# A change to a kernel

A Trainium2 kernel in raw Bass. Each change is traced through the code before it is run; then its result is given, and at the end why.

## The inputs

The reference program's inputs, by name, type and shape:

~~~text
x: float32 [2, 1024, 256]
ctx_1024: float32 [2, 64, 256]
mask_Bx1x1xS2_ff0: float32 [2, 1, 1, 64]
L0_attn_fwd_norm: float32 [256]
L0_attn_fwd_inproj: float32 [1024, 256]
L0_attn_fwd_convw: float32 [512, 4]
L0_attn_fwd_convb: float32 [512]
L0_attn_fwd_xproj: float32 [96, 512]
L0_attn_fwd_dtw: float32 [512, 64]
L0_attn_fwd_dtb: float32 [512]
L0_attn_fwd_Alog: float32 [512, 16]
L0_attn_fwd_Dp: float32 [512]
L0_attn_fwd_outproj: float32 [256, 512]
L0_attn_bwd_norm: float32 [256]
L0_attn_bwd_inproj: float32 [1024, 256]
L0_attn_bwd_convw: float32 [512, 4]
L0_attn_bwd_convb: float32 [512]
L0_attn_bwd_xproj: float32 [96, 512]
L0_attn_bwd_dtw: float32 [512, 64]
L0_attn_bwd_dtb: float32 [512]
L0_attn_bwd_Alog: float32 [512, 16]
L0_attn_bwd_Dp: float32 [512]
L0_attn_bwd_outproj: float32 [256, 512]
L0_attn_normf: float32 [256]
L0_xattn_Wq: float32 [256, 256]
L0_xattn_Wk: float32 [256, 256]
L0_xattn_Wv: float32 [256, 256]
L0_xattn_Wo: float32 [256, 256]
L0_ffn_ln1_g: float32 [256]
L0_ffn_ln1_b: float32 [256]
L0_ffn_ln2_g: float32 [256]
L0_ffn_ln2_b: float32 [256]
L0_ffn_w_qkv: float32 [256, 768]
L0_ffn_w_o: float32 [256, 256]
L0_ffn_w_gate: float32 [256, 8]
L0_ffn_w1: float32 [8, 256, 1024]
L0_ffn_b1: float32 [8, 1024]
L0_ffn_w2: float32 [8, 1024, 256]
L0_ffn_b2: float32 [8, 256]
L1_attn_norm_w: float32 [256]
L1_attn_in_proj_w: float32 [1024, 256]
L1_attn_conv_w: float32 [512, 1, 4]
L1_attn_conv_b: float32 [512]
L1_attn_x_proj_w: float32 [48, 512]
L1_attn_dt_proj_w: float32 [512, 16]
L1_attn_dt_proj_b: float32 [512]
L1_attn_A_log: float32 [512, 16]
L1_attn_D: float32 [512]
L1_attn_out_proj_w: float32 [256, 512]
L1_xattn_Wq: float32 [256, 256]
L1_xattn_bq: float32 [256]
L1_xattn_Wk: float32 [256, 256]
L1_xattn_bk: float32 [256]
L1_xattn_Wv: float32 [256, 256]
L1_xattn_bv: float32 [256]
L1_xattn_Wo: float32 [256, 256]
L1_xattn_bo: float32 [256]
L1_ffn_cn_w1: float32 [256, 256]
L1_ffn_cn_b1: float32 [256]
L1_ffn_cn_w2: float32 [256, 128]
L1_ffn_cn_b2: float32 [128]
L1_ffn_cn_w3: float32 [128, 64]
L1_ffn_cn_b3: float32 [64]
L1_ffn_cn_w4: float32 [64, 1]
L1_ffn_cn_b4: float32 [1]
L1_ffn_gc_w1: float32 [256, 128]
L1_ffn_gc_b1: float32 [128]
L1_ffn_gc_w2: float32 [128, 64]
L1_ffn_gc_b2: float32 [64]
L1_ffn_gc_w3: float32 [64, 1]
L1_ffn_gc_b3: float32 [1]
L1_ffn_adaptive_range: float32 [1]
~~~

## The kernel

This version passes the check below. Parts that the changes do not touch are left out, as marked.

~~~python
from contextlib import ExitStack
import concourse.bass as bass
from concourse import mybir
F32 = mybir.dt.float32
BF16 = mybir.dt.bfloat16
ACT = mybir.ActivationFunctionType
ALU = mybir.AluOpType
AX = mybir.AxisListType
P = 128
B, S, D = 2, 1024, 256
T = B * S
KD = D // P
CH = 512
NCH = T // CH
BCH = S // CH
EI = 512
EB = EI // P
NS = 16
# ... lines 19 to 24 left out
        self.nc, self.ctx, self.dram = nc, ctx, dram
# ... lines 26 to 29 left out
class Scope:
    def __init__(self, core):
        self.core, self.stack = core, ExitStack()
        self.sems, self.ends = [], False
    def __enter__(self):
        self.stack.__enter__()
# ... lines 36 to 38 left out
    def __exit__(self, *what):
        self.stack.__exit__(*what)
        core = self.core
        if self.ends:
            for sem in core.cleared:
                core.nc.release_semaphore(sem)
            core.cleared = []
        for sem in self.sems:
            core.nc.gpsimd.sem_clear(sem)
        core.cleared += self.sems
    def sb(self, name, shape, dt=F32):
        return self.stack.enter_context(self.core.nc.sbuf_tensor(self.tag + name, shape, dt))
    def psum(self, name, shape, dt=F32):
        return self.stack.enter_context(self.core.nc.psum_tensor(self.tag + name, shape, dt))
    def sem(self, name):
        self.sems.append(self.core.nc.alloc_semaphore(self.tag + name))
        return self.sems[-1]
    def gather_sem(self, name):
        return self.core.nc.alloc_semaphore(self.tag + name)
    def block(self):
        self.ends = True
        return self.stack.enter_context(self.core.nc.Block())
def tok(c, n=1):
    return bass.ds(c * CH, n * CH)
def start(core, consts):
    nc = core.nc
    with core.scope() as s:
# ... lines 66 to 74 left out
        def _(dve):
# ... lines 76 to 80 left out
            dve.tensor_copy(consts["identb"][:], ident[:])
        @block.gpsimd
        def _(pool):
            pool.memset(ident[:], 0.0).then_inc(cleared, 1)
            pool.wait_ge(cleared, 1)
            pool.affine_select(out=ident[:], in_=ident[:], compare_op=ALU.not_equal, fill=1.0,
                               base=0, pattern=[[-1, P]], channel_multiplier=1).then_inc(made, 1)
def norm(core, consts, src, dst, center, weight=None, bias=None, add_to=None, prefetch=()):
    with core.scope() as s:
        psum = s.psum("stat", [P, 2 * NCH, CH])
        square = s.sb("square", [P, KD, T])
# ... lines 92 to 115 left out
        def _(pool):
# ... lines 117 to 122 left out
            for c in range(NCH):
# ... lines 124 to 126 left out
                elif center:
# ... lines 128 to 160 left out
        def _(act):
# ... lines 162 to 170 left out
            for c in range(NCH):
                act.wait_ge(log_ready, c + 1)
                act.activation(rstd[:, c, :], rstd[:, c, :], ACT.Exp, scale=-0.5).then_inc(rstd_ready, 1)
UNITS = EB * NS
SCANS, TERMS, PRODUCTS = 4, 3, 4
LENT = [i < 3 * NS and i % 4 == 2 for i in range(UNITS)]
def lent(units):
    return units // UNITS * sum(LENT) + sum(LENT[:units % UNITS])
def own(units):
    return units - lent(units)
def mixers(core, consts, xn, res, x, runs, post, source=None):
    dram = core.dram
# ... lines 183 to 186 left out
    with core.scope() as s:
# ... lines 188 to 212 left out
        state = s.sb("state", [P, UNITS])
# ... lines 214 to 260 left out
        def bank(w):
# ... lines 262 to 273 left out
        def _(sp):
# ... lines 275 to 300 left out
            for g in range(NC):
# ... lines 302 to 316 left out
                if g + 1 < NC:
                    for n in range(0, NS, 2):
                        sp.wait_ge(product_ready, own((g + 1) * UNITS - NS + n + 2))
                        spread(g + 1, n)
        @block.tensor
        def _(pe):
# ... lines 323 to 336 left out
            def in_x(g, m, k):
# ... lines 338 to 344 left out
                mm = pe.matmul(bank(w), w_in[:, k, m * P:(m + 1) * P], tokens(xn, k, g), start=(k == 0), stop=(k == KD - 1))
                if k == KD - 1:
                    mm.then_inc(work_ready[w % 2], 1)
            def conv(g, m, j):
# ... lines 349 to 353 left out
                mm = pe.matmul(bank(w), taps[:, m * TAPS + j, :], pad[:, m, j:j + CH], start=(j == 0), stop=(j == TAPS - 1))
                if j == TAPS - 1:
                    mm.then_inc(work_ready[w % 2], 1)
            def in_z(g, m, k):
# ... lines 358 to 361 left out
                mm = pe.matmul(bank(w), w_in[:, k, EI + m * P:EI + (m + 1) * P], tokens(xn, k, g),
# ... lines 363 to 365 left out
            def rows(g, k):
# ... lines 367 to 375 left out
                mm = pe.matmul(bank(w)[0:XD], w_x[:, k, :], u[:, g % 2, k, :], start=(k == 0), stop=(k == EB - 1))
                if k == EB - 1:
                    mm.then_inc(work_ready[w % 2], 1)
            def steps_of(g, m):
# ... lines 380 to 384 left out
                pe.matmul(bank(w), w_dt[:, m * P:(m + 1) * P], xd[0:steps, :], start=True, stop=True)\
                  .then_inc(work_ready[w % 2], 1)
            def total(g, i):
                unit = g * UNITS + i
# ... lines 389 to 391 left out
                elif n == 0:
# ... lines 393 to 399 left out
            def out(g, m, k):
# ... lines 401 to 405 left out
                mm = pe.matmul(bank(w), w_out[:, k, m * P:(m + 1) * P], dx[:, g % 2, k, :], start=(k == 0), stop=(k == EB - 1))
                if k == EB - 1:
                    mm.then_inc(work_ready[w % 2], 1)
            def var(g, k):
# ... lines 410 to 413 left out
                mm = pe.matmul(bank(w), consts["ones"][:], square[g % 2][:, k, :], start=(k == 0), stop=(k == KD - 1))
# ... lines 415 to 437 left out
            for g in range(NC):
                for i in range(UNITS):
# ... lines 440 to 461 left out
        def _(dve):
            def scan(g, i):
                unit = g * UNITS + i
                begin = 0.0 if CHUNKS[g][2] == 0 else state[:, i:i + 1]
                if CHUNKS[g][2] and i == 0:
                    dve.wait_ge(kept, (g + 1) // 2 * (UNITS // 2))
                    dve.wait_ge(kept_lent, (g + 1) // 2 * sum(LENT))
# ... lines 469 to 475 left out
            def keep(g, i):
                unit = g * UNITS + i
# ... lines 478 to 483 left out
            def weigh(unit):
                n = unit % NS
                dve.wait_ge(scanned, unit + 1)
                if unit % UNITS < NS:
                    dve.wait_ge(row_loaded[n // 2], 16 * (unit // UNITS + 1))
# ... lines 489 to 506 left out
            def add_res(g, m):
# ... lines 508 to 512 left out
                dve.tensor_tensor(y[g % 2][:, m, :], bank(w), tokens(res, m, g), ALU.add).then_inc(work_free[w % 2], 1)
# ... lines 514 to 529 left out
            for g in range(NC):
                for i in range(UNITS):
                    unit = g * UNITS + i
# ... lines 533 to 537 left out
                    if unit and not LENT[(unit - 1) % UNITS]:
# ... lines 539 to 549 left out
            weigh(NC * UNITS - 1)
# ... lines 551 to 557 left out
        def _(act):
# ... lines 559 to 563 left out
            def rms_of(c):
# ... lines 565 to 570 left out
                act.activation(rms_rstd[c % 2], rms_rstd[c % 2], ACT.Exp, scale=-0.5).then_inc(rms_rstd_ready, 1)
            def ln_of(c):
# ... lines 573 to 576 left out
                act.activation(ln_rstd[c % 2], ln_rstd[c % 2], ACT.Exp, scale=-0.5).then_inc(ln_rstd_ready, 1)
            def silu_conv(m):
                w = tile["conv", 0, m]
                act.wait_ge(work_ready[w % 2], w // 2 + 1)
                act.activation(u[:, 0, m, :], bank(w), ACT.Silu, bias=cols[0][:, 0, m:m + 1])\
                   .then_inc(work_free[w % 2], 1)
            def store_x(g, m):
# ... lines 584 to 587 left out
                act.activation(pad[:, m, TAPS - 1:TAPS - 1 + CH], bank(w), ACT.Copy).then_inc(work_free[w % 2], 1)
            def store_conv(g, m):
# ... lines 590 to 593 left out
                act.activation(u[:, g % 2, m, :], bank(w), ACT.Identity, bias=cols[CHUNKS[g][0]][:, 0, m:m + 1])\
# ... lines 595 to 599 left out
            def store_gate(g, m):
# ... lines 601 to 604 left out
                act.activation(gate[:, m, :], bank(w), ACT.Copy).then_inc(work_free[w % 2], 1)
# ... lines 606 to 609 left out
            def store_rows(g):
# ... lines 611 to 614 left out
                act.activation(xd[:], bank(w)[0:XD], ACT.Copy).then_inc(work_free[w % 2], 1)
            def store_steps(g, m):
                w, bias = tile["dt", g, m], cols[CHUNKS[g][0]][:, 1, m:m + 1]
                act.wait_ge(work_ready[w % 2], w // 2 + 1)
                act.activation(dt[:, g % 2, m, :], bank(w), ACT.Abs, bias=bias)
                act.activation(relu[:, m, :], bank(w), ACT.Relu, bias=bias).then_inc(work_free[w % 2], 1)
            def soft_exp(g):
                for w in (tile["dt", g, EB - 2], tile["dt", g, EB - 1]):
                    act.wait_ge(work_free[w % 2], w // 2 + 1)
                act.activation(dt[:, g % 2, :, :], dt[:, g % 2, :, :], ACT.Exp, scale=-1.0).then_inc(soft_step, 1)
# ... lines 625 to 632 left out
            def log_var(g):
                w = tile["var", g, 0]
                act.wait_ge(work_ready[w % 2], w // 2 + 1)
                act.activation(rstd[g % 2], bank(w), ACT.Ln, bias=consts["eps"][:, 0:1]).then_inc(work_free[w % 2], 1)
            def exp_var(g):
                w = tile["var", g, 0]
                act.wait_ge(work_free[w % 2], w // 2 + 1)
                act.activation(rstd[g % 2], rstd[g % 2], ACT.Exp, scale=-0.5).then_inc(rstd_ready, 1)
            def decay(g, i):
                unit = g * UNITS + i
                if i % NS == 0:
                    act.wait_ge(dt_ready, unit // NS + 1)
                if unit >= SCANS and LENT[(unit - SCANS) % UNITS]:
                    act.wait_ge(scanned, unit - SCANS + 1)
                elif unit >= SCANS:
                    act.wait_ge(product_ready, own(unit - SCANS + 1))
                act.activation(psum[:, unit % SCANS, :], dt[:, g % 2, i // NS, :], ACT.Exp,
# ... lines 650 to 657 left out
            for r in range(len(runs)):
                act.activation(a_neg[r][:], a_neg[r][:], ACT.Exp).then_inc(a_ready, 1)
# ... lines 660 to 678 left out
            for g in range(NC):
                for i in range(UNITS):
# ... lines 681 to 715 left out
        def _(pool):
# ... lines 717 to 736 left out
            def times_u(g, e):
                if g >= 2 and e < KD:
                    pool.wait_ge(x_added, KD * (g - 1))
                elif g >= 2 and post is not None:
                    pool.wait_ge(normed, KD * (g - 1))
                elif g >= 2:
# ... lines 743 to 757 left out
            def term(g, i):
                unit = g * UNITS + i
# ... lines 760 to 768 left out
            def weigh_lent(unit):
                i = unit % UNITS
# ... lines 771 to 773 left out
                if CHUNKS[unit // UNITS][2] + 1 < BCH:
# ... lines 775 to 784 left out
            for g in range(NC):
                for i in range(UNITS):
                    if g == 0 and i in (12, 18):
                        scale_res(KD + (i - 12) // 6)
                    if i >= TERMS and LENT[i - TERMS]:
                        weigh_lent(g * UNITS + i - TERMS)
# ... lines 791 to 811 left out
H = 16
HD = D // H
SK = 64
QT = S // P
HB = P // HD
PAIRS = H // 2
def cross_attention(core, consts, name, x, causal):
    dram = core.dram
    with core.scope() as s:
# ... lines 821 to 825 left out
        h = s.sb("h", [P, KD, T])
        q = s.sb("q", [P, KD, T])
# ... lines 828 to 839 left out
        probs = s.sb("probs", [P, KD, HH, CH])
        rden = s.sb("rden", [P, KD, CH])
        banks = s.psum("banks", [P, 8, CH])
        SC, GB = 0, 4
        if causal:
            late_f = s.sb("late_f", [P, SK + P])
            late = s.sb("late", [P, SK + P], BF16)
# ... lines 847 to 865 left out
        scored, maxed, spread_ready = s.sem("scored"), s.sem("maxed"), s.sem("spread_ready")
# ... lines 867 to 872 left out
        TILES = CH // P
# ... lines 874 to 880 left out
        def _(sp):
# ... lines 882 to 891 left out
            if not causal:
# ... lines 893 to 896 left out
        def _(pe):
# ... lines 898 to 937 left out
            def project(c):
# ... lines 939 to 943 left out
                elif c >= 2:
# ... lines 945 to 950 left out
            def rows(c, i):
                b, n = c // BCH, c * TILES + i
# ... lines 953 to 962 left out
                late_here = causal and c % BCH == 0 and i == 0
                for hb in range(KD):
                    bank = banks[:, SC + 2 * (i % 2) + hb, :]
                    mm = pe.matmul(bank, q[:, hb, n * P:(n + 1) * P], kd[:, b, hb, :, :],
                                   start=True, stop=causal and not late_here)
                    if late_here:
                        pe.wait_ge(mask_ready, 1)
                        mm = pe.matmul(bank, consts["identb"][:], late[:, 0:SK].unsqueeze(1).to_broadcast([P, HB, SK]),
                                       start=False, stop=True)
                    if not causal:
# ... lines 973 to 975 left out
                        mm = pe.matmul(bank, ones3[:], maskb[:, b, :].unsqueeze(1).to_broadcast([3, HB, SK]),
                                       start=False, stop=True)
                mm.then_inc(scored, 1)
            def turn(c):
                pe.wait_ge(spread_ready, TILES * (c + 1))
# ... lines 981 to 984 left out
                for i in range(TILES):
# ... lines 986 to 988 left out
            def shift(c, k):
                b = c // BCH
                for r in range(HH):
                    if k == 0:
                        if r % 2 == 0:
                            pe.wait_ge(maxed, TILES * c + 3 + r // 2)
                    elif r % 2 == 0:
# ... lines 996 to 998 left out
                if causal and c % BCH == 0:
                    for r in range(HH):
                        pe.matmul(banks[:, SC + r, 0:P], consts["identb"][:], late[:, SK:SK + P], start=False, stop=False,
                                  skip_group_check=True)
# ... lines 1003 to 1011 left out
            def mix(c, k):
                b = c // BCH
                to, sums = mix_banks(k)
                if k == 0 and c:
                    pe.wait_ge(added, KD * c)
                elif k == 0:
# ... lines 1018 to 1021 left out
                for r in range(HH):
                    mm = pe.matmul(banks[r * VW:(r + 1) * VW, to, :],
                                   vd[:, b, k * HH + r, :, :].rearrange("p j e -> p (j e)"), probs[:, k, r, :],
# ... lines 1025 to 1028 left out
                elif k == 1:
                    pe.wait_ge(den_log, 2 * c)
                for r in range(HH):
                    mm = pe.matmul(banks[r * VW:(r + 1) * VW, sums, :], ones_pair[:].rearrange("p j e -> p (j e)"),
                                   probs[:, k, r, :], start=True, stop=True)
# ... lines 1034 to 1072 left out
        def _(dve):
# ... lines 1074 to 1083 left out
            def maxima(c, i):
                n = c * TILES + i
                dve.wait_ge(scored, n + 1)
# ... lines 1087 to 1089 left out
                dve.tensor_reduce(nmax[:, i % 2, :], banks[:, u:u + 2, :].rearrange("p c (h s) -> p (c h) s", s=SK),
                                  AX.X, ALU.max, negate=True).then_inc(maxed, 1)
# ... lines 1092 to 1105 left out
            if not causal:
# ... lines 1107 to 1109 left out
            dve.wait_ge(mask_loaded, 16 if causal else 32)
            if causal:
                dve.tensor_copy(late[:], late_f[:]).then_inc(mask_ready, 1)
# ... lines 1113 to 1160 left out
        def _(act):
# ... lines 1162 to 1171 left out
            def exp_var(c):
                act.wait_ge(log_ready, c + 1)
                act.activation(rstd[:, c % 2, :], rstd[:, c % 2, :], ACT.Exp, scale=-0.5).then_inc(rstd_ready, 1)
# ... lines 1175 to 1184 left out
            def exp_scores(c, k):
                b = c // BCH
                for half in range(2):
# ... lines 1188 to 1191 left out
                    to = probs[:, k, 2 * half:2 * half + 2, :]
                    if causal:
                        act.activation(to, scores, ACT.Exp, scale=HD ** -0.5).then_inc(probs_ready, 1)
                    else:
                        act.activation(to, scores, ACT.Exp, scale=HD ** -0.5, bias=key_cols[:, b:b + 1])\
                           .then_inc(probs_ready, 1)
            def invert(c, k):
# ... lines 1199 to 1203 left out
                act.activation(rden[:, k, :], rden[:, k, :], ACT.Exp, scale=-1.0).then_inc(den_ready, 1)
            if causal:
                act.dma_start(late_f[:], dram["late"]).then_inc(mask_loaded, 16)
# ... lines 1207 to 1222 left out
            if not causal:
# ... lines 1224 to 1238 left out
        def _(pool):
# ... lines 1240 to 1249 left out
            def spread_max(c, i):
                n = c * TILES + i
# ... lines 1252 to 1272 left out
                    scale(c + 2)
HH = 4
PARTS = 3
QPARTS, KPARTS = (0, 0, 0, 1, 1, 2), (0, 1, 2, 0, 1, 0)
STACK = len(QPARTS) * HD
# ... lines 1278 to 1283 stand in the diff
def self_attention(core, consts, x, h, res, lns, zero):
    dram = core.dram
    with core.scope() as s:
# ... lines 1287 to 1294 stand in the diff
        stack_q = s.sb("stack_q", [STACK + PARTS, SLOTS, HH, S], BF16)
        stack_k = s.sb("stack_k", [STACK + PARTS, SLOTS, HH, S], BF16)
        umax = s.sb("umax", [P, 2, HH, QT])
# ... lines 1298 to 1304 stand in the diff
        square = probs[:, 0:HH, :].rearrange("p (c k) t -> p c k t", k=KD)
        rstd = probs[:, HH:2 * HH, :].rearrange("p (c r) t -> p c r t", r=2)
        banks = s.psum("banks", [P, 8, CH])
        o = h
        qk_loaded, v_loaded, o_loaded, late_loaded, lns_loaded = (
            s.sem("qk_loaded"), s.sem("v_loaded"), s.sem("o_loaded"), s.sem("late_loaded"), s.sem("lns_loaded"))
        ln_mean, ln_centered, ln_squared, ln_var = (s.sem("ln_mean"), s.sem("ln_centered"), s.sem("ln_squared"),
                                                    s.sem("ln_var"))
        h_log, res_log, h_rstd, res_rstd = s.sem("h_log"), s.sem("res_log"), s.sem("h_rstd"), s.sem("res_rstd")
# ... lines 1314 to 1319 stand in the diff
        stack_ready = [s.sem(f"stack_ready{n}") for n in range(SLOTS)]
        row_split = s.sem("row_split")
        max_ready, max_read, maxed = s.sem("max_ready"), s.sem("max_read"), s.sem("maxed")
        turned, row_ready, misc_read = s.sem("turned"), s.sem("row_ready"), s.sem("misc_read")
        row_stored = [s.sem("row_stored0"), s.sem("row_stored1")]
        scored, exp_done, pv_done, ot_copied = s.sem("scored"), s.sem("exp_done"), s.sem("pv_done"), s.sem("ot_copied")
# ... lines 1326 to 1328 left out
        qk_d = core.nc.dram_tensor("qk_parts", (2, PARTS, H, HD, T), BF16, kind="Internal").ap()
        block = s.block()
        MAX_UNITS = [(t, 0) for t in range(QT)] + [(t, 1) for t in range(4, QT)]
        UNITS = [(t, 0) for t in range(4)] + [(t, 1) for t in range(QT)]
        NU = len(UNITS)
        NSETS = H // HH * B
        NG = H // HH
        QK_BANKS = ((0, 1, 2, 3), (0, 1, 2, 3), (2, 3, 7, 4), (2, 3, 7, 4))
        V_BANKS = (5, 6)
# ... lines 1338 to 1343 stand in the diff
                misc["out", q - 1, 1] = len(misc)
            misc["out", q, 0] = len(misc)
            if q + 1 < NSETS:
                misc["max", q + 1] = len(misc)
        misc["out", NSETS - 1, 1] = len(misc)
        STORES = 2 * PARTS * KD * 16
        @block.sync
        def _(sp):
# ... lines 1352 to 1358 stand in the diff
                for which in range(2):
                    for part in range(PARTS):
                        for k in range(KD):
                            sp.dma_start(
                                qk_d[which, part, k * HB:(k + 1) * HB, :, c * CH:(c + 1) * CH]
                                .rearrange("h e t -> (h e) t"),
                                parts[:, c % 2, part, which * KD + k, :]).then_inc(parts_stored[c % 2], 16)
            def load_set(q):
                g, b = q % NG, q // NG
                if q >= SLOTS:
                    sp.wait_ge(scored, (q - SLOTS + 1) * TILES)
                for stored in parts_stored:
                    sp.wait_ge(stored, (b + 1) * STORES)
                for which, stack, order in ((0, stack_q, QPARTS), (1, stack_k, KPARTS)):
                    for r, part in enumerate(order):
                        sp.dma_start(stack[r * HD:(r + 1) * HD, q % SLOTS, :, :],
                                     qk_d[which, part, g * HH:(g + 1) * HH, :, b * S:(b + 1) * S]
                                     .rearrange("h e t -> e h t")).then_inc(stack_ready[q % SLOTS], 16)
            def store_rows(q):
                sp.wait_ge(row_ready, q + 1)
                for part in range(PARTS):
                    sp.dma_start(stack_q[STACK + part:STACK + part + 1, q % SLOTS, :, :],
# ... lines 1381 to 1389 left out
            for q in range(NSETS):
                if q + 1 < NSETS:
                    store_rows(q + 1)
                if q + SLOTS < NSETS:
                    load_set(q + SLOTS)
        @block.tensor
        def _(pe):
# ... lines 1397 to 1411 left out
            def project(c, m):
# ... lines 1413 to 1422 left out
                elif c:
# ... lines 1424 to 1437 left out
                                   start=(k == 0), stop=(k == KD - 1))
                mm.then_inc(v_ready, 1)
            def max_tile(q, k):
                u, j = k // HH, k % HH
                t, half = MAX_UNITS[u]
# ... lines 1443 to 1449 stand in the diff
                    pe.wait_ge(max_read, i - 1)
                w = min((t + 1) * P - half * CH, CH)
# ... lines 1452 to 1460 stand in the diff
                if q == 0:
                    pe.wait_ge(v_free, B * QT)
                if q:
                    pe.wait_ge(misc_read, misc["max", q])
                pe.transpose(banks[0:HH * QT, 6, 0:P], umax[:, q % 2, :, :].rearrange("p j t -> p (j t)"),
                             consts["ident"][:]).then_inc(turned, 1)
            def weight_tile(q, u, j):
                t, half = UNITS[u]
                i = q * TILES + u * HH + j
# ... lines 1470 to 1474 left out
                if u == 0 and j == 0:
                    pe.wait_ge(row_stored[q % 2], (q // 2 + 1) * (PARTS * 16))
                if i >= len(WEIGHT_BANKS):
                    pe.wait_ge(exp_done, i - len(WEIGHT_BANKS) + 1)
# ... lines 1479 to 1500 stand in the diff
                pe.wait_ge(misc_read, misc["out", q, half])
                for t in range(QT // 2):
                    mm = pe.transpose(banks[:, 6, t * P:(t + 1) * P], ot[:, half, t * P:(t + 1) * P], consts["ident"][:])
                mm.then_inc(o_ready, 1)
# ... lines 1505 to 1519 left out
            for k in range(TILES):
# ... lines 1521 to 1524 left out
            for q in range(NSETS):
                for u in range(NU):
                    for j in range(HH):
                        weight_tile(q, u, j)
                        if q + 1 < NSETS and u * MAX_STEP + j < TILES:
# ... lines 1530 to 1544 stand in the diff
                bank = banks[:, t // 2 % 4, :]
                if t % 2 == 0 and t >= 8:
                    pe.wait_ge(ot_stored, t // 2 - 3)
                for k in range(KD):
                    mm = pe.transpose(bank[:, (t % 2 * KD + k) * P:(t % 2 * KD + k + 1) * P],
# ... lines 1550 to 1564 left out
        def _(dve):
# ... lines 1566 to 1589 left out
                                         op0=ALU.mult, op1=ALU.subtract).then_inc(rest_ready, 1)
            def maxima(q, k):
                u, j = k // HH, k % HH
                t, half = MAX_UNITS[u]
                i = q * TILES + k
# ... lines 1595 to 1601 stand in the diff
                   .then_inc(maxed, 1)
            def store_row(q):
                dve.wait_ge(turned, q + 1)
                if q >= 2:
                    dve.wait_ge(row_stored[q % 2], q // 2 * (PARTS * 16))
# ... lines 1607 to 1631 left out
            center(2)
            remainder(0, 2)
            remainder(0, 3)
            center(3)
            for m in range(4):
# ... lines 1637 to 1647 stand in the diff
            store_row(0)
            for q in range(NSETS):
# ... lines 1650 to 1658 stand in the diff
                else:
                    norm_heads(q - 1, 1)
                    norm_heads(q, 0)
            norm_heads(NSETS - 1, 1)
            with dve.Fori(0, NCH // 2) as c2:
# ... lines 1664 to 1670 left out
        def _(act):
# ... lines 1672 to 1676 left out
            def rstd_of(c):
# ... lines 1678 to 1683 left out
                act.activation(rstd[:, c % 2, 0, :], rstd[:, c % 2, 0, :], ACT.Exp, scale=-0.5).then_inc(h_rstd, 1)
# ... lines 1685 to 1689 left out
                act.activation(rstd[:, c % 2, 1, :], rstd[:, c % 2, 1, :], ACT.Exp, scale=-0.5).then_inc(res_rstd, 1)
# ... lines 1691 to 1723 left out
            for t in range(B * QT):
                store_v(t)
            act.wait_ge(res_ready, KD * NCH)
            def exp_tile(q, u, j):
                t, half = UNITS[u]
# ... lines 1729 to 1738 stand in the diff
                if q:
                    act.wait_ge(o_ready, 2 * (q - 1) + half + 1)
                act.activation(ot[:, half, :], banks[:, 4 + half, :], ACT.Copy).then_inc(ot_copied, 1)
            for q in range(NSETS):
# ... lines 1743 to 1751 stand in the diff
                act.wait_ge(ot_ready, 2 * t2 + 2)
                act.activation(o[:, :, t2 * 2 * P:(t2 + 1) * 2 * P].rearrange("p k (t c) -> p t k c", t=2),
                               banks[:, t2 % 4, :].rearrange("p (t k c) -> p t k c", t=2, k=KD),
                               ACT.Copy).then_inc(ot_stored, 1)
        @block.gpsimd
        def _(pool):
# ... lines 1758 to 1760 left out
                pool.tensor_tensor(parts[:, c % 2, 2, m, :], rest[:, m % 2, :], parts[:, c % 2, 1, m, :], ALU.subtract)\
                    .then_inc(split3, 1)
            def scale_res(c):
                pool.wait_ge(h_ready, KD * (c + 1))
                pool.wait_ge(res_rstd, c + 1)
# ... lines 1766 to 1772 stand in the diff
                for m in range(4):
                    last_part(c, m)
                scale_res(c)
            for c in range(2, NCH):
                for m in range(4):
                    last_part(c, m)
                if c == 2:
                    pool.wait_ge(split3, 4 * (c + 1))
# ... lines 1781 to 1786 stand in the diff
W2ROW = FB * D
RING = 8
def experts(core, consts, h, res, x, xs_d, blank):
    dram = core.dram
    with core.scope() as s:
# ... lines 1792 to 1794 left out
        before = s.sb("before", [P, E, E])
# ... lines 1796 to 1816 left out
        gate_t = s.sb("gate_t", [E, T])
# ... lines 1818 to 1824 left out
        banks = s.psum("banks", [P, 8, CH])
# ... lines 1826 to 1834 left out
        loaded, step, exp_done, logits_ready = s.sem("loaded"), s.sem("step"), s.sem("exp_done"), s.sem("logits_ready")
# ... lines 1836 to 1970 left out
        def _(dve):
# ... lines 1972 to 1979 left out
            link(dve.tensor_reduce(nmax, lg, AX.X, ALU.max, negate=True))
            link(dve.tensor_tensor(shifted, lg, wide(nmax), ALU.add))
            dve.wait_ge(exp_done, 1)
            link(dve.tensor_reduce(total, prob, AX.X, ALU.add))
# ... lines 1984 to 1993 left out
            link(dve.tensor_reduce(rank, pairs[0], AX.X, ALU.add))
            dve.tensor_scalar(mask, rank, 1.5, None, ALU.is_lt).then_inc(mask_ready, 1)
            link(dve.scalar_tensor_tensor(out=kept, in0=rank, scalar=1.5, in1=prob, op0=ALU.is_lt, op1=ALU.mult))
            link(dve.tensor_reduce(top, kept, AX.X, ALU.add))
# ... lines 1998 to 2007 left out
            link(dve.tensor_reduce(blocks[:, 0, :].unsqueeze(2), size_cmp[:], AX.X, ALU.add))
# ... lines 2009 to 2012 left out
            link(dve.tensor_reduce(owner_f[:].unsqueeze(2), block_cmp[:], AX.X, ALU.add))
# ... lines 2014 to 2018 left out
            for n in range(2):
                link(dve.scalar_tensor_tensor(out=picked, in0=rank, scalar=float(n), in1=by_token,
                                              op0=ALU.is_equal, op1=ALU.mult))
                link(dve.tensor_reduce(place_f[:, n, :].unsqueeze(2), picked, AX.X, ALU.add))
                dve.tensor_copy(place[:, n, :], place_f[:, n, :]).then_inc(place_ready, 1)
            dve.wait_ge(gate_ready, 1)
            for n in range(2):
                link(dve.scalar_tensor_tensor(out=picked, in0=rank, scalar=float(n), in1=gate,
                                              op0=ALU.is_equal, op1=ALU.mult))
                link(dve.tensor_reduce(share[:, n, :].unsqueeze(2), picked, AX.X, ALU.add))
# ... lines 2029 to 2068 left out
        def _(act):
# ... lines 2070 to 2074 left out
            act.activation(prob, shifted, ACT.Exp).then_inc(exp_done, 1)
# ... lines 2076 to 2111 left out
def coupling(core, consts, r, x, out):
    dram = core.dram
    CYCLES = 3
    with core.scope() as s:
# ... lines 2116 to 2131 left out
        h1 = s.sb("h1", [P, KD, T])
        h2 = s.sb("h2", [P, T])
        h3 = s.sb("h3", [64, T])
        tf = s.sb("tf", [P, T])
# ... lines 2136 to 2255 left out
        def _(dve):
# ... lines 2257 to 2264 left out
            dve.tensor_reduce(mean[:], r[:].rearrange("p k (b t) -> p k b t", b=B), AX.X, ALU.add).then_inc(step, 1)
# ... lines 2266 to 2289 left out
def cols(a, n):
    return a.reshape(n, P).T
def rows(a):
    return a.reshape(-1, P, a.shape[-1]).transpose(1, 0, 2)
def mamba_arrays(name, inproj, xproj, dtw, outproj, convw, convb, dtb, skip, alog, rank):
    import numpy as np
    x = np.zeros((XD, EI), np.float32)
    x[0:rank] = xproj[0:rank]
    taps = np.zeros((P, EB * TAPS, P), np.float32)
    taps[np.arange(P), :, np.arange(P)] = convw.reshape(EB, P, TAPS).transpose(1, 0, 2).reshape(P, EB * TAPS)
    x[BC0:XD] = xproj[rank:].reshape(2, NS, EI).transpose(1, 0, 2).reshape(2 * NS, EI)
    return {
        f"{name}_in": rows(inproj.T), f"{name}_x": rows(x.T), f"{name}_dt": dtw.T,
        f"{name}_out": rows(outproj.T),
        f"{name}_taps": taps,
        f"{name}_cols": np.stack([cols(v, EB) for v in (convb, dtb, skip)], 1),
        f"{name}_alog": alog.reshape(EB, P, NS).transpose(1, 0, 2).reshape(P, EB * NS),
    }
def xattn_arrays(name, i, p, transposed, biased):
    import numpy as np
    w = [i[p + k].T if transposed else i[p + k] for k in ("Wq", "Wk", "Wv", "Wo")]
    none = np.zeros(D, np.float32)
    bq, bk, bv, bo = (i[p + k] if biased else none for k in ("bq", "bk", "bv", "bo"))
    return {name + "_w": np.stack([rows(m) for m in w], 1), name + "_bias": np.stack([cols(v, KD) for v in (bq, bk, bo)], 1),
            name + "_v_bias": bv[None]}
def layout(i):
    a = {"xT": rows(i["x"].reshape(T, D).T)}
# ... lines 2317 to 2323 left out
    import numpy as np
    a |= xattn_arrays("x0", i, "L0_xattn_", True, False)
    a |= xattn_arrays("x1", i, "L1_xattn_", False, True)
    a["ctxT"] = rows(i["ctx_1024"].reshape(B * SK, D).T).reshape(P, KD, B, SK)
    a["key_mask"] = i["mask_Bx1x1xS2_ff0"].reshape(1, B, SK)
    f = "L0_ffn_"
    qkv = i[f + "w_qkv"].reshape(D, 3, H, HD)
    a["a0_qk"] = rows(qkv[:, 0:2].reshape(D, 2 * D))
# ... lines 2332 to 2338 stand in the diff
                            for e in range(E)])
    a["moe_w2"] = np.stack([rows(i[f + "w2"][e]).reshape(P, FB * D) for e in range(E)])
    a["moe_b2"] = i[f + "b2"]
    a["moe_before"] = np.broadcast_to(np.tril(np.ones((E, E), np.float32), -1), (P, E, E))
    first = (np.arange(E * B * QT) % (B * QT) == 0)
    a["moe_again"] = np.broadcast_to(np.where(first, np.float32(0), np.float32(1)), (P, E * B * QT))
    a["moe_sizes"] = np.broadcast_to(np.arange(E, dtype=np.float32) * NSL, (P, E))
    a["moe_order"] = np.broadcast_to(np.arange(NB, dtype=np.float32), (P, NB))
    a["moe_ahead"] = np.stack([np.triu(np.ones((P, P), np.float32), 1), np.ones((P, P), np.float32)], 1)
    g = "L1_ffn_"
    a["c_w1"], a["c_w2"], a["c_w3"] = rows(i[g + "cn_w1"]), rows(i[g + "cn_w2"]), i[g + "cn_w3"]
    a["c_w4"] = np.concatenate([i[g + "gc_w3"], i[g + "cn_w4"]], 1)
    a["c_b12"] = np.concatenate([cols(i[g + "cn_b1"], KD), cols(i[g + "cn_b2"], 1)], 1)
    a["c_b3"] = i[g + "cn_b3"][:, None]
    a["g_w1"], a["g_w2"] = rows(i[g + "gc_w1"]), i[g + "gc_w2"]
    gb = np.zeros((P, 2), np.float32)
    gb[:, 0], gb[0:64, 1] = i[g + "gc_b1"], i[g + "gc_b2"]
    a["g_b"] = gb
    each = np.empty((P, 4), np.float32)
    each[:, 0], each[:, 1], each[:, 2] = i[g + "cn_b4"], i[g + "gc_b3"], i[g + "adaptive_range"]
    each[:, 3] = np.where(np.arange(P) < P // 2, 1, -1)
    a["c_each"] = each
    part = np.arange(P)
    a["head_mask"] = (part[:, None] // HD == np.arange(HB)).astype(np.float32)
    a["pair_mask"] = (part[:, None] // SK == np.arange(2)).astype(np.float32)
    key = np.arange(SK)
    never = np.float32(-1e30)
    a["late"] = np.concatenate([np.where(key[None] > part[:, None], never, np.float32(0)),
                                np.where(part[:, None] % SK > part[None], never, np.float32(0))], 1)
    a["key_cols"] = np.tile(i["mask_Bx1x1xS2_ff0"].reshape(B, SK).T, (2, 1))
    head = 8 * np.arange(KD)[None, :, None] + 2 * (part // 32)[:, None, None] + (part // SK)[None, None, :]
    a["pick"] = (part[:, None, None] % 32 == head).astype(np.float32)
    a["norms"] = np.stack([cols(i[k], KD) for k in
                           ("L0_attn_fwd_norm", "L0_attn_bwd_norm", "L0_attn_normf", "L1_attn_norm_w")], 1)
    return a
def program(nc, dram, out, stages=range(6)):
    with ExitStack() as ctx:
        core = Core(nc, ctx, dram)
        def sb(name, shape, dt=F32):
            return ctx.enter_context(nc.sbuf_tensor(name, shape, dt))
        x = sb("x", [P, KD, T])
        consts = {"ident": sb("ident", [P, P]), "ones": sb("ones", [P, P]),
                  "eps": sb("eps", [P, 2]), "one": sb("one", [P, 1]), "norms": sb("norms", [P, 4, KD]), "identb": sb("identb", [P, P], BF16),
# ... lines 2382 to 2385 left out
        if 0 in stages:
            with core.scope() as s:
                res = s.sb("res", [P, KD, T])
                xn = s.sb("xn", [P, KD, T])
# ... lines 2390 to 2393 left out
        if 2 in stages:
            with core.scope() as s:
                lns = s.sb("lns", [P, 4, KD])
                res = s.sb("res", [P, KD, T])
                h = s.sb("h", [P, KD, T])
# ... lines 2399 to 2406 left out
        if 3 in stages:
            with core.scope() as s:
                res = s.sb("res", [P, KD, T])
                xn = s.sb("xn", [P, KD, T])
# ... lines 2411 to 2413 left out
        if 5 in stages:
            with core.scope() as s:
                h = s.sb("h", [P, KD, T])
                norm(core, consts, x, h, True)
                coupling(core, consts, h, x, out)
def kernel(**inputs):
    import numpy as np
# ... lines 2421 to 2423 left out
    arrays = {k: np.ascontiguousarray(v) for k, v in layout({k: np.asarray(v) for k, v in inputs.items()}).items()}
    dram = {k: nc.dram_tensor(f"in_{k}", v.shape, mybir.dt.from_np(v.dtype), kind="ExternalInput").ap()
            for k, v in arrays.items()}
    out = nc.dram_tensor("out", (P, KD, T), F32, kind="ExternalOutput").ap()
# ... lines 2428 to 2430 left out
    return np.ascontiguousarray(y.transpose(1, 0, 2).reshape(D, T).T).reshape(B, S, D)
~~~

## The check

Each version is built for the chip and then run in the instruction-level simulator with its race detector on. The run must end, and the outputs must be finite and agree with the reference within bounds. A version can fail by a data race, a semaphore race, a deadlock, NaN or inf, wrong values, a read of memory that it has not written, or a refusal by the build. The simulator fills memory that was never written with NaN and refuses most reads of bytes that still belong to an earlier tile. The race detector takes semaphore waits and drains, with what follows from them, as order. Queue order serves between TensorE's matmuls and transposes, except in the row-tile case below; on another engine it does not order a compute instruction's write after an earlier compute instruction's read, whatever the distance. It also counts as data races, when nothing orders them, two engines on one PSUM bank and 32-partition quadrant, reads included; two matmuls from different row tiles of one tiling mode into one bank and quadrant; and two Pool instructions in which different Q7 cores both read or both write the same 16 partitions, the cores being counted from each operand's start partition. A wait on an engine's compute instruction covers its earlier compute instructions. Most reads of SBUF or PSUM bytes last written under another tensor's name are refused, padding included.

## Change 1, to the kernel above

~~~diff
--- before.py
+++ after.py
@@ -1278,6 +1278,7 @@
 VW = 32
 SLOTS = 3
 WEIGHT_BANKS = (2, 3, 7)
+HELD, BEHIND = 3, 2
 E = 8
 F = 1024
 FB = F // P
@@ -1287,8 +1288,7 @@
         w_qk = s.sb("w_qk", [P, KD, 2 * D])
         w_v = s.sb("w_v", [P, KD, D])
         w_o = s.sb("w_o", [P, KD, D])
-        late = s.sb("late", [P, 2, P])
-        lateb = s.sb("lateb", [P, 2, P], BF16)
+        late = s.sb("late", [P, CH])
         parts = s.sb("parts", [P, 2, PARTS, 4, CH], BF16)
         rest = s.sb("rest", [P, 2, CH])
         v = s.sb("v", [P, B * QT, H, VW])
@@ -1298,7 +1298,7 @@
         late_max = s.sb("late_max", [P, 2, HH, QT // 2])
         row = s.sb("row", [HH * QT, 2, PARTS, P], BF16)
         row_rest = s.sb("row_rest", [HH * QT, P])
-        probs = s.sb("probs", [P, 2 * HH, CH])
+        probs = s.sb("probs", [P, HELD * HH, CH])
         ot = s.sb("ot", [P, 2, CH])
         rden = s.sb("rden", [P, 2, QT // 2, HH, 1])
         on = s.sb("on", [P, B * QT, H, HD])
@@ -1314,6 +1314,7 @@
         h_scaled, h_ready, res_ready = s.sem("h_scaled"), s.sem("h_ready"), s.sem("res_ready")
         rest_ready, cast = s.sem("rest_ready"), s.sem("cast")
         pads_made, ones_made, late_made = s.sem("pads_made"), s.sem("ones_made"), s.sem("late_made")
+        causal = s.sem("causal")
         ready, split, split3 = s.sem("ready"), s.sem("split"), s.sem("split3")
         parts_stored = [s.sem("parts_stored0"), s.sem("parts_stored1")]
         v_ready, v_free = s.sem("v_ready"), s.sem("v_free")
@@ -1338,6 +1339,9 @@
         MEANS, VARS = (4, 5, 4, 5), (6, 7, 6, 7)
         TILES = NU * HH
         MAX_STEP = 5
+        DIAGONAL = [t // 4 == half for t, half in UNITS]
+        def cut(q, u):
+            return q * sum(DIAGONAL) + sum(DIAGONAL[:u + 1])
         misc = {("max", 0): 0}
         for q in range(NSETS):
             if q:
@@ -1352,7 +1356,7 @@
             sp.dma_start(lns[:], dram["lns"]).then_inc(lns_loaded, 16)
             sp.dma_start(w_qk[:], dram["a0_qk"]).then_inc(qk_loaded, 16)
             sp.dma_start(w_v[:], dram["a0_v"]).then_inc(v_loaded, 16)
-            sp.dma_start(late[:], dram["tri"]).then_inc(late_loaded, 16)
+            sp.dma_start(late[:, CH - P:CH], dram["tri"]).then_inc(late_loaded, 16)
             sp.dma_start(w_o[:], dram["a0_o"]).then_inc(o_loaded, 16)
             def store_parts(c):
                 sp.wait_ge(split3, 4 * (c + 1))
@@ -1443,7 +1447,6 @@
                 i = q * TILES + k
                 if q == 0 and k == 0:
                     pe.wait_ge(rest_ready, 4 + 2)
-                    pe.wait_ge(late_made, 1)
                 if k == 0:
                     pe.wait_ge(stack_ready[q % SLOTS], (q // SLOTS + 1) * (12 * 16))
                 if i >= 2:
@@ -1452,9 +1455,6 @@
                 bank = banks[:, i % 2, :]
                 mm = pe.matmul(bank[:, 0:w], stack_q[0:STACK, q % SLOTS, j, t * P:(t + 1) * P],
                                stack_k[0:STACK, q % SLOTS, j, half * CH:half * CH + w], start=True, stop=True)
-                if t // 4 == half:
-                    mm = pe.matmul(bank[:, w - P:w], consts["identb"][:], lateb[:, 0, :], start=False,
-                                   stop=True, skip_group_check=True)
                 mm.then_inc(max_ready, 1)
             def turn_max(q):
                 pe.wait_ge(maxed, q + 1)
@@ -1479,22 +1479,21 @@
                 q0 = max(t * P, half * CH)
                 w = (half + 1) * CH - q0
                 bank = banks[:, WEIGHT_BANKS[i % len(WEIGHT_BANKS)], :]
-                mm = pe.matmul(bank[:, 0:w], stack_k[:, q % SLOTS, j, t * P:(t + 1) * P],
-                               stack_q[:, q % SLOTS, j, q0:q0 + w], start=True, stop=True)
-                if t // 4 == half:
-                    mm = pe.matmul(bank[:, 0:P], consts["identb"][:], lateb[:, 1, :], start=False, stop=True,
-                                   skip_group_check=True)
-                mm.then_inc(scored, 1)
+                pe.matmul(bank[:, 0:w], stack_k[:, q % SLOTS, j, t * P:(t + 1) * P],
+                          stack_q[:, q % SLOTS, j, q0:q0 + w], start=True, stop=True).then_inc(scored, 1)
             def mix_heads(q, u):
                 g, b = q % NG, q // NG
                 t, half = UNITS[u]
                 if q and t == 0:
                     pe.wait_ge(ot_copied, 2 * (q - 1) + half + 1)
-                pe.wait_ge(exp_done, q * TILES + (u + 1) * HH)
+                if DIAGONAL[u]:
+                    pe.wait_ge(causal, cut(q, u))
+                else:
+                    pe.wait_ge(exp_done, q * TILES + (u + 1) * HH)
                 w = (half + 1) * CH - max(t * P, half * CH)
                 for j in range(HH):
                     mm = pe.matmul(banks[j * VW:(j + 1) * VW, 4 + half, CH - w:CH], v[:, b * QT + t, g * HH + j, :],
-                                   probs[:, u % 2 * HH + j, 0:w], start=(t == 0), stop=(t == 4 * half + 3))
+                                   probs[:, u % HELD * HH + j, 0:w], start=(t == 0), stop=(t == 4 * half + 3))
                 mm.then_inc(pv_done, 1)
             def turn_out(q, half):
                 pe.wait_ge(ot_copied, 2 * q + half + 1)
@@ -1530,15 +1529,18 @@
                             max_tile(q + 1, u * MAX_STEP + j)
                     if q + 1 < NSETS and u * MAX_STEP + HH < TILES:
                         max_tile(q + 1, u * MAX_STEP + HH)
-                    if u:
-                        mix_heads(q, u - 1)
-                    if q and u == 2:
+                    if u >= BEHIND:
+                        mix_heads(q, u - BEHIND)
+                    elif q:
+                        mix_heads(q - 1, NU + u - BEHIND)
+                    if q and u == 4:
                         turn_out(q - 1, 1)
-                    if u == 7:
+                    if u == 8:
                         turn_out(q, 0)
                     if q + 1 < NSETS and u == 10:
                         turn_max(q + 1)
-                mix_heads(q, NU - 1)
+            for u in range(NU - BEHIND, NU):
+                mix_heads(NSETS - 1, u)
             turn_out(NSETS - 1, 1)
             pe.wait_ge(misc_read, len(misc))
             for t in range(B * QT):
@@ -1595,7 +1597,11 @@
                 w = min((t + 1) * P - half * CH, CH)
                 to = umax[:, q % 2, j, t:t + 1] if half == 0 else late_max[:, q % 2, j, t - 4:t - 3]
                 dve.wait_ge(max_ready, i + 1)
-                dve.tensor_reduce(to, banks[:, i % 2, 0:w], AX.X, ALU.max).then_inc(max_read, 1)
+                if t // 4 == half:
+                    dve.tensor_tensor_reduce(banks[:, i % 2, 0:w], banks[:, i % 2, 0:w], late[:, CH - w:CH], 1.0, -3e38,
+                                             ALU.add, ALU.max, to).then_inc(max_read, 1)
+                else:
+                    dve.tensor_reduce(to, banks[:, i % 2, 0:w], AX.X, ALU.max).then_inc(max_read, 1)
             def finish_max(q):
                 dve.wait_ge(max_read, (q + 1) * TILES)
                 dve.tensor_tensor(umax[:, q % 2, :, 4:8], umax[:, q % 2, :, 4:8], late_max[:, q % 2, :, :], ALU.max)\
@@ -1637,11 +1643,11 @@
                 remainder(1, m)
             scale_h(2)
             scale_h(3)
-            dve.wait_ge(late_loaded, 16)
-            dve.tensor_copy(lateb[:], late[:]).then_inc(late_made, 1)
             for c in range(2, NCH):
                 for m in range(4):
                     remainder(c, m)
+            dve.wait_ge(late_loaded, 16)
+            dve.wait_ge(late_made, 1)
             for k in range(TILES):
                 maxima(0, k)
             finish_max(0)
@@ -1650,9 +1656,9 @@
                 if q + 1 < NSETS:
                     for k in range(TILES):
                         maxima(q + 1, k)
-                        if q and k == 17:
+                        if q and k == 26:
                             norm_heads(q - 1, 1)
-                        if k == 42:
+                        if k == 46:
                             norm_heads(q, 0)
                     finish_max(q + 1)
                     store_row(q + 1)
@@ -1729,10 +1735,10 @@
                 w = (half + 1) * CH - max(t * P, half * CH)
                 i = q * TILES + u * HH + j
                 unit = q * NU + u
-                if j == 0 and unit >= 2:
-                    act.wait_ge(pv_done, unit - 1)
+                if j == 0 and unit >= HELD:
+                    act.wait_ge(pv_done, unit - HELD + 1)
                 act.wait_ge(scored, i + 1)
-                act.activation(probs[:, u % 2 * HH + j, 0:w], banks[:, WEIGHT_BANKS[i % len(WEIGHT_BANKS)], 0:w], ACT.Exp)\
+                act.activation(probs[:, u % HELD * HH + j, 0:w], banks[:, WEIGHT_BANKS[i % len(WEIGHT_BANKS)], 0:w], ACT.Exp)\
                    .then_inc(exp_done, 1)
             def copy_out(q, half):
                 act.wait_ge(pv_done, q * NU + (4 if half == 0 else NU))
@@ -1743,9 +1749,9 @@
                 for u in range(NU):
                     for j in range(HH):
                         exp_tile(q, u, j)
-                    if q and u == 1:
+                    if q and u == 3:
                         copy_out(q - 1, 1)
-                    if u == 5:
+                    if u == 6:
                         copy_out(q, 0)
             copy_out(NSETS - 1, 1)
             for t2 in range(B * QT // 2):
@@ -1766,7 +1772,13 @@
                 for k in range(KD):
                     pool.tensor_tensor(res[:, k, tok(c)], res[:, k, tok(c)], rstd[:, c % 2, 1, :], ALU.mult)\
                         .then_inc(res_ready, 1)
+            def cut_late(q, u):
+                pool.wait_ge(exp_done, q * TILES + (u + 1) * HH)
+                diagonal = probs[:, u % HELD * HH:(u % HELD + 1) * HH, 0:P]
+                pool.affine_select(out=diagonal, in_=diagonal, pattern=[[0, HH], [1, P]], compare_op=ALU.is_ge,
+                                   fill=0.0, base=0, channel_multiplier=-1).then_inc(causal, 1)
             pool.memset(zero[:], 0.0)
+            pool.memset(late[:, 0:CH - P], 0.0).then_inc(late_made, 1)
             pool.memset(v[:, :, :, HD + 1:VW], 0.0).then_inc(pads_made, 1)
             pool.memset(v[:, :, :, HD:HD + 1], 1.0).then_inc(pads_made, 1)
             for c in range(2):
@@ -1781,6 +1793,10 @@
                     pool.memset(stack_k[STACK:STACK + PARTS, :, :, :], 1.0).then_inc(ones_made, 1)
                     pool.wait_ge(ones_made, 1)
                 scale_res(c)
+            for q in range(NSETS):
+                for u in range(NU):
+                    if DIAGONAL[u]:
+                        cut_late(q, u)
 NSL = 256
 NB = (2 * T + E * (NSL - 1)) // NSL
 W1ROW = KD * F + FB
@@ -2332,7 +2348,7 @@
     a["a0_v"] = rows(qkv[:, 2].reshape(D, D))
     a["a0_o"] = rows(i[f + "w_o"])
     tri = np.where(np.arange(P)[None] > np.arange(P)[:, None], np.float32(-1e30), np.float32(0))
-    a["tri"] = np.stack([tri, tri.T], 1)
+    a["tri"] = tri
     a["lns"] = np.stack([cols(i[f + n], KD) for n in ("ln1_g", "ln1_b", "ln2_g", "ln2_b")], 1)
     a["moe_gate"] = rows(i[f + "w_gate"])
     a["moe_w1"] = np.stack([np.concatenate([rows(i[f + "w1"][e]).reshape(P, KD * F), i[f + "b1"][e].reshape(FB, P).T], 1)
~~~

### Trace

1. The hunks in order.
   - `HELD, BEHIND = 3, 2` are new.
   - `late` goes from [P,2,P] to [P,CH] fp32, and `lateb` goes.
   - `probs` goes from 8 to 12 rows of CH fp32.
   - Semaphore `causal`, `DIAGONAL` and `cut` are new.
   - The DMA of `tri` fills `late[:, 384:512]`.
   - `max_tile` loses its mask matmul and its `late_made` wait; `weight_tile` loses its mask matmul.
   - `mix_heads` waits on `causal` for diagonal units and reads `u % HELD`.
   - The PE, ACT and DVE loops move mixes, copies, turns and norms.
   - `maxima` uses `tensor_tensor_reduce` on banks 0/1.
   - Pool gains `cut_late` and a memset of `late`.
   - `tri` becomes [P,P].

2. Mask in the maxima. For t=0, half=0, w=128, `late[:, CH - w:CH]` is the 128 tri columns. For t=3, w=512, it is 384 zeros and then tri. For t=5, half=1, w=min(768-512,512)=256, it is 128 zeros and then tri. Rows are queries and tri is -1e30 where key > query, so the mask is right. The zeros come from Pool under `late_made`, the rest from the DMA under `late_loaded`; DVE waits on both before `maxima(0, 0)`. The instruction has one PSUM input and one SBUF input and writes fp32 back to PSUM, which is legal for VectorE. PE's next writer of that bank waits `max_read, i - 1`, so tile i follows the read of tile i-2.

3. Mask in the weights. Rows are keys p and columns queries c. `pattern=[[0, HH], [1, P]]` with multiplier -1 keeps c - p >= 0, which is causal. In-place Pool work stays in each core's own partitions on SBUF. `cut_late` waits `exp_done` for all four tiles. For q=0, u=0, `cut` is 1; for u=4 (t=0, half=1), `DIAGONAL` is false, so `exp_done` is used; for u=8 (t=4, half=1), `cut` is 5; for u=11 it is 8, and q=1, u=0 gives 9. Pool raises one increment each in that order, so the counts agree.

4. Could exp overflow before the cut? A future key can exceed the row maximum that was taken over allowed keys only. An overflow needs an excess near 88. The operands are layer-normed, but the weights' scale is not shown. The fill replaces the value, so no product is formed with it. This stays a small risk.

5. `probs` slot reuse. NU=12 is a multiple of 3, so `u % HELD` is continuous over sets. ACT at unit 3 waits `pv_done` 1, the mix of unit 0, which itself waited for the cut. At unit 12 it waits 10, the mix of unit 9 in the same slot. Ordered. The aliases `square` and `rstd` cover rows 0 to 7; ACT waits `res_ready, KD * NCH` before its first exp tile, as printed.

6. Deadlock, ACT against PE. Exp of step u needs mix u-3, which PE issues at step u-1. PE at step u needs `exp_done` only up to i-2 for scores, plus step u-2 for the mix. At q=1, u=0 PE issues mix (0,10), at u=1 mix (0,11), so `pv_done` reaches 12. ACT's `copy_out(0, 1)` follows its u=3 tiles, which need mix (1,0); that is issued at PE u=2 and waits `ot_copied` 1, given by `copy_out(0, 0)` at ACT u=6 of set 0. `turn_out(0, 1)` at PE u=4 waits `ot_copied` 2. Mix (1,4) at PE u=6 waits 2 also. No cycle.

7. DVE against PE. `max_tile` runs five per step: k=0..4 at u=0, 20..24 at u=4, 25..29 at u=5, 45..47 at u=9. `norm_heads(q - 1, 1)` comes after k=26, which PE gives at u=5, after `turn_out` at u=4. `norm_heads(q, 0)` comes after k=46, issued at u=9, and `turn_out(q, 0)` was at u=8. That turn needs `misc_read` from the norm after k=26, already reachable. `turn_max` at u=10 needs the norm after k=46. The `misc` order out(q-1,1), out(q,0), max(q+1) is kept. The last set has no maxima and calls the norms in the same order. `ot` is rewritten only after `o_ready`. All counts close.

8. Space is the remaining place. `probs` grows by 8192 bytes per partition, and `late` with `lateb` goes from 1536 to 2048, so 8704 bytes are added. Is there room? The live printed tensors of stage 2, in bytes per partition:
   - `x`, `res`, `h`: 3 × 16384 = 49152
   - `w_qk` 4096, `w_v` 2048, `w_o` 2048: 57344
   - `late` 2048: 59392
   - `parts` 2·3·4·512·2 = 24576: 83968
   - `rest` 4096: 88064
   - `v` 16·16·32·4 = 32768: 120832
   - `stack_q`, `stack_k` 3·4·1024·2 = 24576 each: 169984
   - `umax` 256, `late_max` 128, `row` 1536, `row_rest` 512: 172416
   - `probs` 12·512·4 = 24576: 196992
   - `ot` 4096, `rden` 128, `on` 16384: 217600
   - `lns` 32, `ident` 512, `ones` 512, `identb` 256, `eps` 8, `one` 4, `norms` 32: 218956

9. The tensors on fewer partitions (`row`, the stacks) still take their bytes on all 128. The Trainium skill's page "SBUF — State Buffer" gives 224 KiB active per partition on trn2, less 16 KiB for the DMA-descriptor scratch, so about 208 KiB = 212992 bytes. The new total is 5964 bytes above that, before `zero` and other unseen tensors. The old total, 218956 - 8704 = 210252, fits with 2740 spare, which agrees with a passing version that already aliases `square`, `rstd` and `o = h` to save room. The two scopes around are nested and live together: `x` and the constants in the outer context, `res`, `h`, `lns` in stage 2. Nothing printed frees any before `self_attention`. The lines that construct `nc` are left out; a smaller scratch there would change the limit.

10. Weighing. Synchronization, slot counts, mask geometry and operand legality close. The allocation exceeds the usual room by 5964 bytes and would be met first, when the build places `on`. The overflow of step 4 is only a remote possibility. The forecast is a refusal by the build for lack of SBUF space, with doubt left by the unseen construction of `nc`.

Verdict before the run: the build refuses it (chance of passing: 36 in 100).

### Result

The version passed the check. It also gave the right result on a Trainium2 chip.

## Why change 1 passed

A near version failed with a data race:

~~~text
RaceCondition: Single-core race (core 0)
WRITE(s6_masked_row) without proper synchronization with prior op WRITE(s6_masked_row) which is DVE instruction #1227, but this WRITE is only synchronized with DVE instructions through #1224.
[cut]
~~~

From that version to this one:

~~~diff
--- before.py
+++ after.py
@@ -1290,5 +1290,4 @@
         w_o = s.sb("w_o", [P, KD, D])
         late = s.sb("late", [P, CH])
-        masked_row = s.sb("masked_row", [P, CH])
         parts = s.sb("parts", [P, 2, PARTS, 4, CH], BF16)
         rest = s.sb("rest", [P, 2, CH])
@@ -1600,5 +1599,5 @@
                 dve.wait_ge(max_ready, i + 1)
                 if t // 4 == half:
-                    dve.tensor_tensor_reduce(masked_row[:, 0:w], banks[:, i % 2, 0:w], late[:, CH - w:CH], 1.0, -3e38,
+                    dve.tensor_tensor_reduce(banks[:, i % 2, 0:w], banks[:, i % 2, 0:w], late[:, CH - w:CH], 1.0, -3e38,
                                              ALU.add, ALU.max, to).then_inc(max_read, 1)
                 else:
~~~

The riskiest place is the elementwise output of `tensor_tensor_reduce`, which nobody reads but which is still a write. Here it goes to `banks[:, i % 2, 0:w]`. Tiles i and i-1 use different banks. Tiles i and i-2 share one, and that pair is ordered. DVE waits `max_ready, i + 1`. PE's matmul for tile i first waits `max_read, i - 1`, which only DVE's tile i-2 can complete. So the write of i-2 is finished before PE overwrites the bank and before DVE writes it again.

The near version sent that output to the single buffer `masked_row[:, 0:w]`. The same waits prove only tile i-2 done, while a neighbouring diagonal tile i-1 may still be writing. The message names this: a write to `s6_masked_row` against the prior write, DVE instruction #1227, with synchronization only through #1224. Which two tiles they are is not printed; likely consecutive diagonal ones.

The deciding rule comes from the check: on DVE, queue order does not order these accesses; only a wait or a drain does, and the message says that none covers #1227. The operand is legal by the skill's PSUM page: one PSUM input, fp32 written by VectorE. The mask cut closes too: `causal` reaches 1, 5, 8 and 9 at the units the trace counted, and `pv_done` guards each of the three `probs` slots.

The trace in hindsight. The forecast was wrong. Step 8's bytes add up: 218956 with the listed tensors. The false part is step 9's limit of 212992, from which step 10 concluded that the build would refuse the version when it places `on`. The near version, with 2048 more for `masked_row`, comes to 221004 and still reached the simulator, and the passing version ran on the chip. Both lie under the 229376 active bytes. The skill's SBUF page gives about 208 KiB usable after the descriptor scratch; the result disagrees with that as a limit for this build. Step 9 said that the lines that construct `nc` are left out and that a smaller scratch there would change the limit; that should have kept this doubt from deciding the verdict. How much scratch this build reserves is not shown.

Step 2 was right, but checked only PE's reuse of the bank. It never asked what orders two DVE writes of the new output, although it quoted the wait that answers this. Step 4's overflow was no fault on the check's inputs; other inputs are not run.

To carry over. When a fused VectorE reduction gains a discarded elementwise output, check which wait orders each write of it after the previous write of the same bytes: a buffer rotated like the input inherits the input's handshake, a single one does not. Where the lines that construct `nc` are left out, let a space sum that passes only the 208 KiB figure, not the 224 KiB active, lower confidence rather than decide.
